# A change to a kernel

A Trainium2 kernel in raw Bass. Each change is traced through the code before it is run; then its result is given, and at the end why.

## The inputs

From the reference program:

~~~python
kernel_name = 'mk_perceiver_d2_seqx_r4_64f019'
~~~

The reference program's inputs, by name, type and shape:

~~~text
x: float32 [16, 64, 256]
ctx_1024: float32 [16, 256, 256]
mask_BxS2_ik0: int32 [16, 256]
L0_xattn_ln_l_w: float32 [256]
L0_xattn_ln_l_b: float32 [256]
L0_xattn_ln_c_w: float32 [256]
L0_xattn_ln_c_b: float32 [256]
L0_xattn_Wq: float32 [256, 1024]
L0_xattn_Wkv: float32 [256, 2048]
L0_xattn_Wo: float32 [1024, 256]
L0_xattn_bo: float32 [256]
L0_attn_wq: float32 [256, 64]
L0_attn_bq: float32 [64]
L0_attn_wqc: float32 [64, 128]
L0_attn_bqc: float32 [128]
L0_attn_wqr: float32 [256, 128]
L0_attn_bqr: float32 [128]
L0_attn_wkv: float32 [256, 64]
L0_attn_bkv: float32 [64]
L0_attn_wkr: float32 [256, 128]
L0_attn_bkr: float32 [128]
L0_attn_wkc: float32 [64, 128]
L0_attn_bkc: float32 [128]
L0_attn_wv: float32 [64, 256]
L0_attn_bv: float32 [256]
L0_attn_wo: float32 [256, 256]
L0_attn_bo: float32 [256]
L0_ffn_ln1_g: float32 [256]
L0_ffn_ln1_b: float32 [256]
L0_ffn_ln2_g: float32 [256]
L0_ffn_ln2_b: float32 [256]
L0_ffn_Wq: float32 [256, 256]
L0_ffn_Wk: float32 [256, 256]
L0_ffn_Wv: float32 [256, 256]
L0_ffn_Wo: float32 [256, 256]
L0_ffn_Wg: float32 [256, 8]
L0_ffn_W1: float32 [8, 256, 1024]
L0_ffn_b1: float32 [8, 1024]
L0_ffn_W2: float32 [8, 1024, 256]
L0_ffn_b2: float32 [8, 256]
L1_xattn_Wq: float32 [256, 256]
L1_xattn_bq: float32 [256]
L1_xattn_Wk: float32 [256, 256]
L1_xattn_bk: float32 [256]
L1_xattn_Wv: float32 [256, 256]
L1_xattn_bv: float32 [256]
L1_xattn_Wo: float32 [256, 256]
L1_xattn_bo: float32 [256]
L1_attn_W_Q: float32 [256, 256]
L1_attn_W_K: float32 [256, 256]
L1_attn_W_V: float32 [256, 256]
L1_attn_W_O: float32 [256, 256]
L1_ffn_k0: bool [512, 1024]
L1_ffn_k1: bool [1024, 1024]
L1_ffn_k2: bool [1024, 256]
L1_ffn_s0: float32 []
L1_ffn_s1: float32 []
L1_ffn_s2: float32 []
~~~

## The kernel

This version passes the check below. Parts that the changes do not touch are left out, as marked.

~~~python
from contextlib import ExitStack
import numpy as np
import concourse.bass as bass
from concourse import mybir
F32 = mybir.dt.float32
F32R = mybir.dt.float32r
BF16 = mybir.dt.bfloat16
U8 = mybir.dt.uint8
U32 = mybir.dt.uint32
I32 = mybir.dt.int32
ALU = mybir.AluOpType
ACT = mybir.ActivationFunctionType
# ... lines 13 to 15 left out
T = B * N // P
KD = D // P
H = 16
INNER = 1024
VW = 66
XVW = 18
# ... lines 22 to 36 left out
def build(nc, a, out):
    with ExitStack() as ctx:
# ... lines 39 to 47 left out
        ps = ctx.enter_context(nc.psum_tensor("ps", [P, 8, 512], F32))
# ... lines 49 to 117 left out
        before = sb("before", [P, P], BF16)
        ones = sb("ones", [P, P], BF16)
# ... lines 120 to 124 left out
        class X0:
            cin = sb("x0cin", [P, 2, 4, D])
            cn = sb("x0cn", [P, 4, D])
            lat = sb("x0lat", [P, D])
# ... lines 129 to 135 left out
            v = sb("x0v", [P, 4, H, VW])
# ... lines 137 to 150 left out
        class SB:
            hT = sb("sa_hT", [P, KD, P])
# ... lines 153 to 156 left out
            v = [sb(f"sa_v{i}", [P, H, XVW]) for i in range(3)]
# ... lines 158 to 161 left out
            rinv = sb("sa_rinv", [P, H])
# ... lines 163 to 202 left out
        class X1:
# ... lines 204 to 209 left out
            v = [sb(f"x1v{i}", [P, 4, H, XVW]) for i in range(2)]
# ... lines 211 to 213 left out
            rinv = sb("x1rinv", [P, H])
# ... lines 215 to 267 left out
        ROW_BASE = {k: i * T for i, k in enumerate(("mla", "ffn", "moe", "x1", "attn", "mlp"))}
        LEAD = 5
        ITEMS = [("mla", _t) for _t in range(LEAD)]
        for _t in range(LEAD, T):
            ITEMS += [("ffn", _t - LEAD), ("mla", _t)]
        LAST_MLA = len(ITEMS) - 1
        ITEMS += [("ffn", _t) for _t in range(T - LEAD, T)] + [("attn", _t) for _t in range(T)]
        SPANS = ((0, 2 * T), (2 * T, 3 * T))
        NEXT = {"mla": "ffn", "ffn": "moe", "attn": "mlp"}
        def is_mla(n):
            return 0 <= n < len(ITEMS) and ITEMS[n][0] == "mla"
        def mla_pair(n):
            return is_mla(n) and is_mla(n + 1)
        def is_ffn(n):
            return 0 <= n < len(ITEMS) and ITEMS[n][0] == "ffn"
        def routed(span, n):
            return span == 0 and n < 2 * T and is_ffn(n)
        ROWS = {(k, _t): n * T + _t for k, n in (("mla", 0), ("mlp", 5)) for _t in range(T)}
        ROWS.update({(NEXT[k], _t): T + n for n, (k, _t) in enumerate(ITEMS[:2 * T])})
        _order = [("x1", 0), ("x1", 1)]
        for _t in range(T):
            _order += [("x1", _t + 2)] * (_t + 2 < T) + [("attn", _t - 1)] * (_t > 0)
        X1_ROWS = {k: 3 * T + n for n, k in enumerate(_order + [("attn", T - 1)])}
        ROWS.update(X1_ROWS)
        _order = [0]
        for _n in range(-2, 2 * T + 2):
            _order += [_n + 3] * (_n + 3 < 2 * T) + [("moe", _n - 2)] * (is_ffn(_n - 2) and _n - 2 < 2 * T)
        ROW_APPLIED = {k: i + 1 for i, k in enumerate(_order)}
        ROW_APPLIED.update({2 * T + _t: 4 * T + _t + 1 for _t in range(T)})
        def row_statistics(dve, src, s, idx):
            dve.wait_ge(rn_rstd, idx + 1)
            dve.sem_inc(dve_go, 1)
            nc.vector.bn_stats(rn_st[:, s, :], src).then_inc(rn_stats, 1)
# ... lines 301 to 327 left out
        class Ring:
            def __init__(self, banks, fills, by_dve, fill, by_act_sem, by_dve_sem, more_by_dve=()):
                self.banks, self.fills, self.fill = banks, fills, fill
# ... lines 331 to 338 left out
            def wait_emptied(self, eng, t, k):
                eng.wait_ge(*self.emptied[self.at[t, k]])
            def wait_filled(self, eng, t, k):
                eng.wait_ge(self.fill, self.at[t, k] + 1)
            def wait_free(self, pe, t, k):
                n = self.at[t, k] - len(self.banks)
                if n >= 0:
                    pe.wait_ge(*self.emptied[n])
        class SA:
            fill = sem("sa_fill")
# ... lines 349 to 361 left out
            exp = sem("sa_exp")
# ... lines 363 to 365 left out
        class C0:
            fill, by_act, by_dve = SA.fill, SA.by_act, SA.by_dve
# ... lines 368 to 372 left out
            ones = sem("c0_ones")
            scores = sem("c0_scores")
            exp = sem("c0_exp")
            clip = sem("c0_clip")
            pv = sem("c0_pv")
# ... lines 378 to 381 left out
        FILLS = [(("x0", 0), k) for k in ("cT0", "cT1", "lat", "q0", "q1") + tuple(f"K{i}" for i in range(4)) + tuple(f"A{g}{par}" for g in range(4) for par in range(2))]
        for t in range(T):
            nxt = t + 1 < T
            FILLS += [(("x0", t), f"v{i}") for i in range(2 * (t > 0), 4)]
            FILLS += [(("x0", t + 1), k) for k in ("cT0", "cT1", "lat") if nxt]
            FILLS += [(("x0", t), f"v{i}") for i in range(4, 8)]
            if nxt:
                FILLS += [(("x0", t + 1), k) for k in ("q0", "q1", "A00", "A01")] + [(("x0", t), "T0")]
                FILLS += [(("x0", t + 1), k) for k in ("A10", "A11", "v0", "A20", "A21")] + [(("x0", t), "T1")]
                FILLS += [(("x0", t + 1), k) for k in ("v1", "A30", "A31")] + [(("x0", t), "y")]
            else:
# ... lines 393 to 406 stand in the diff
            for _n in range(_lo - (0 if _lo else 1), _hi + (1 if _lo else 4)):
                def _at(m, *kinds):
                    return [(m, k) for k in kinds if _lo <= m < _hi]
                def _routed(m, k):
                    return [(m, k)] if routed(_lo, m) else []
                FILLS += _at(_n, "neg")
                FILLS += _at(_n + 2, *(("lat", "rope", "qkc") if is_mla(_n + 2) else ("k", "q"))) + _at(_n - 1, "pv")
                _early = mla_pair(_n + 2)
                FILLS += _routed(_n - 3, "router") + _at(_n + 2, "v") + _at(_n + 3, "hT") * _early + _at(_n - 1, "T", "y")
                FILLS += _at(_n + 3, "hT") * (not _early) + _routed(_n - 2, "mT") + _routed(_n - 3, "rank")
        _more = [(n, "v") for n, (k, _) in enumerate(ITEMS) if k == "mla"] + [(n, k) for n, k in FILLS if k[0] == "A"]
        _more += [(("x1", t), k) for t in range(T) for k in ("cT0", "q", "k1")]
        RS = Ring([ps[:, i, :] for i in range(4)], FILLS, ("cT1", "q1", "K1", "K3", "v1", "v3", "v5", "v7", "T1", "rope", "k", "pv", "y", "router", "rank"),
                  SA.fill, SA.by_act, SA.by_dve, _more)
# ... lines 421 to 423 left out
        def wait_emptied(eng, t, k):
            RS.wait_emptied(eng, ("x0", t), k)
# ... lines 426 to 429 left out
        S_BANK, PV_BANK = (4, 5), 6
        def pe_x0(pe):
            g = X0
            def fill_cT(t, i):
# ... lines 434 to 439 left out
                last.then_inc(C0.fill, 1)
            def fill_lat(t):
                wait_bank(pe, t, "lat")
                dst = bank_of(t, "lat")
                for i in range(KD):
                    last = nc.tensor.transpose(dst[:, i * P:i * P + P], g.lat[:, i * P:i * P + P], ident)
                last.then_inc(C0.fill, 1)
            def fill_q(t, i):
                if i == 0:
                    if t == 0:
                        pe.wait_ge(ld["x0q"], 16)
                    wait_emptied(pe, t, "lat")
# ... lines 452 to 458 left out
                last.then_inc(C0.fill, 1)
            def fill_K(i):
# ... lines 461 to 468 left out
                last.then_inc(C0.fill, 1)
            def fill_A(t, gr):
# ... lines 471 to 480 left out
                for j in range(4):
                    for par in range(2):
# ... lines 483 to 485 left out
                        if j == 3:
                            last.then_inc(C0.fill, 1)
            def fill_v(t, i):
                tok, half = i // 2, i % 2
                if i == 0:
                    pe.wait_ge(C0.cT_lo, t + 1)
                    if t == 0:
                        pe.wait_ge(C0.w_lo, KD)
                wait_bank(pe, t, f"v{i}")
                dst = bank_of(t, f"v{i}")
                hi, lo = g.cT_hi[t % 2], g.cT_lo[t % 2]
                for k in range(KD):
                    for n, (m, w) in enumerate(((hi, g.wv_hi), (hi, g.wv_lo), (lo, g.wv_hi))):
                        last = nc.tensor.matmul(dst, m[:, k, tok * P:tok * P + P], w[:, k, half * 512:half * 512 + 512],
                                                start=(k == 0 and n == 0), stop=(k == KD - 1 and n == 2))
                last.then_inc(C0.fill, 1)
            def scores(t, u):
# ... lines 503 to 506 left out
                if 8 * t + u > 1:
                    pe.wait_ge(C0.exp, 8 * t + u - 1)
# ... lines 509 to 515 left out
            def values(t, pg):
# ... lines 517 to 520 left out
                if pg == 0:
                    if t == 0:
                        pe.wait_ge(C0.ones, 1)
# ... lines 524 to 531 left out
                last.then_inc(C0.pv, 1)
            def fill_T(t, pg):
# ... lines 534 to 538 left out
                last.then_inc(C0.fill, 1)
            def fill_y(t):
                if t == 0:
                    pe.wait_ge(ld["x0o"], 16)
                wait_emptied(pe, t, "T0")
                wait_emptied(pe, t, "T1")
                wait_bank(pe, t, "y")
                for k in range(8):
                    last = nc.tensor.matmul(bank_of(t, "y")[:, 0:D], g.attT[:, k, :], g.wo[:, k, :], start=(k == 0), stop=(k == 7))
                last.then_inc(C0.fill, 1)
# ... lines 549 to 557 left out
            for t in range(T):
                nxt = t + 1 < T
                for i in range(4):
                    if t == 0 or i > 1:
                        fill_v(t, i)
# ... lines 563 to 567 left out
                for i in range(4, 8):
                    fill_v(t, i)
# ... lines 570 to 572 left out
                if nxt:
# ... lines 574 to 579 left out
                    fill_v(t + 1, 0)
                    fill_A(t + 1, 2)
                    fill_T(t, 1)
                    fill_v(t + 1, 1)
                    fill_A(t + 1, 3)
                    fill_y(t)
            return values, fill_T, fill_y
        def act_x0(act):
            g = X0
            def cT(t):
                wait_filled(act, t, "cT0")
                nc.scalar.activation(g.cT[:, 0, :], bank_of(t, "cT0"), ACT.Identity, bias=vec("ln_c_b", 0), scale=vec("ln_c_w", 0)).then_inc(C0.by_act, 1)
            def lat(t):
                wait_filled(act, t, "lat")
                for i in range(KD):
                    last = nc.scalar.activation(g.latT[:, i, :], bank_of(t, "lat")[:, i * P:i * P + P], ACT.Identity,
# ... lines 596 to 609 left out
            def v(t, i):
                wait_filled(act, t, f"v{i}")
                nc.scalar.activation(g.v[:, i // 2, 0:8, 0:64], bank_of(t, f"v{i}").rearrange("p (h d) -> p h d", h=8), ACT.Copy).then_inc(C0.by_act, 1)
            def exp(t, u):
                act.wait_ge(C0.scores, 8 * t + u + 1)
                nc.scalar.activation(g.pT[:, u, :], ps[:, S_BANK[u % 2], :], ACT.Exp, scale=64.0 ** -0.5).then_inc(C0.exp, 1)
# ... lines 616 to 619 left out
            lat(0)
# ... lines 621 to 628 left out
            for t in range(T):
# ... lines 630 to 632 left out
                exp(t, 0)
                exp(t, 1)
                v(t, 2)
                exp(t, 2)
                exp(t, 3)
                if nxt:
                    cT(t + 1)
                    lat(t + 1)
                v(t, 4)
                exp(t, 4)
                exp(t, 5)
                v(t, 6)
                exp(t, 6)
                exp(t, 7)
# ... lines 647 to 665 left out
        def dve_x0(dve):
            g = X0
            def norm(t, part):
                xt = x[:, t, :]
                srcs = [g.cin[:, t % 2, k, :] for k in range(4)] + [xt]
                dsts = [g.cn[:, k, :] for k in range(4)] + [g.lat[:, :]]
# ... lines 672 to 676 left out
                elif part == 2:
                    if t > 0:
                        wait_filled(dve, t - 1, "lat")
                    ln_apply(dve, srcs, dsts, 2 * t)
                    dve.wait_ge(ln_done, 2 * t + 1)
                    ln_statistics(dve, [g.lat[:, :]], 2 * t + 1)
                else:
                    ln_apply(dve, [g.lat[:, :]], [g.lat[:, :]], 2 * t + 1)
            def cT(t):
                wait_filled(dve, t, "cT1")
                nc.vector.tensor_scalar(g.cT[:, 1, :], bank_of(t, "cT1"), vec("ln_c_w", 1), vec("ln_c_b", 1), ALU.mult, ALU.add).then_inc(C0.by_dve, 1)
                wait_emptied(dve, t, "cT0")
                wait_emptied(dve, t, "cT1")
# ... lines 690 to 705 left out
            def v(t, i):
                wait_filled(dve, t, f"v{i}")
                nc.vector.tensor_copy(g.v[:, i // 2, 8:16, 0:64], bank_of(t, f"v{i}").rearrange("p (h d) -> p h d", h=8)).then_inc(C0.by_dve, 1)
            def attend(t, pg):
                n = 2 * t + pg
                dve.wait_ge(C0.pv, n + 1)
                pv = ps[:, PV_BANK:PV_BANK + 2, 0:4 * VW].rearrange("p a (j d) -> p a j d", j=4)
                nc.vector.reciprocal(g.rinv[:, :, :], pv[:, :, :, 64]).then_inc(C0.rinv, 1)
                dve.wait_ge(C0.rinv, n + 1)
                nc.vector.tensor_tensor(g.att[:, 4 * pg:4 * pg + 4, :].rearrange("p j (a d) -> p a j d", a=2), pv[:, :, :, 0:64],
                                        g.rinv[:, :, :].rearrange("p a (j o) -> p a j o", o=1).broadcast_to((P, 2, 4, 64)), ALU.mult).then_inc(C0.att, 1)
# ... lines 717 to 719 left out
            def residual(t):
                xt = x[:, t, :]
                wait_filled(dve, t, "y")
                nc.vector.tensor_tensor(xt, bank_of(t, "y")[:, 0:D], xt, ALU.add).then_inc(C0.by_dve, 1)
                wait_emptied(dve, t, "y")
                nc.vector.tensor_tensor(xt, xt, rows[:, 0, :], ALU.add).then_inc(C0.x_done, 1)
                dve.wait_ge(C0.x_done, t + 1)
                row_statistics(dve, xt, t % 2, ROW_BASE["mla"] + t)
# ... lines 728 to 730 left out
            nc.vector.memset(g.v[:, :, :, 64:VW], 1.0).then_inc(C0.ones, 1)
# ... lines 732 to 743 left out
            for t in range(T):
# ... lines 745 to 760 left out
                attend(t, 0)
                if nxt:
                    q(t + 1)
                    A_lower(t + 1, 0)
                    attend(t, 1)
# ... lines 766 to 770 left out
                    residual(t)
                if t == 1:
                    self_tables(dve)
            return attend, attT, residual
        def pool_x0(pool):
            g = X0
            low, high = float(np.exp(np.float32(-11.0))), float(np.exp(np.float32(11.0)))
            def clip(t, u):
                pool.wait_ge(C0.exp, 8 * t + u + 1)
# ... lines 780 to 784 left out
            nc.gpsimd.memset(ones[:, :], 1.0).then_inc(pool_setup, 1)
            pool.wait_ge(pool_setup, 6)
            nc.gpsimd.affine_select(before[:, :], ones[:, :], [[1, P]], ALU.is_ge, 0.0, base=-1, channel_multiplier=-1).then_inc(pool_setup, 1)
# ... lines 788 to 795 left out
        class C1:
            fill, by_act, by_dve = SA.fill, SA.by_act, SA.by_dve
            w_hi = sem("c1_w_hi")
            w_lo = sem("c1_w_lo")
            ones = sem("c1_ones")
# ... lines 801 to 806 left out
            exp = sem("c1_exp")
# ... lines 808 to 810 left out
        class R1:
            def bank(t, k):
                return RS.bank(("x1", t), k)
            def wait_emptied(eng, t, k):
                RS.wait_emptied(eng, ("x1", t), k)
            def wait_filled(eng, t, k):
                RS.wait_filled(eng, ("x1", t), k)
            def wait_free(pe, t, k):
                RS.wait_free(pe, ("x1", t), k)
        Q1 = ps[:, 4:8, :]
        def pe_x1(pe):
            g = X1
            def fill_cT(t, i):
# ... lines 824 to 828 left out
                last.then_inc(C1.fill, 1)
            def fill_lat(t):
                pe.wait_ge(rn_done, ROW_BASE["x1"] + t + 1)
                R1.wait_free(pe, t, "lat")
                for i in range(KD):
                    last = nc.tensor.transpose(R1.bank(t, "lat")[:, i * P:i * P + P], h[:, i * P:i * P + P], ident)
                last.then_inc(C1.fill, 1)
            def fill_q(t):
                R1.wait_emptied(pe, t, "lat")
# ... lines 838 to 842 left out
                last.then_inc(C1.fill, 1)
            def fill_k(t, i):
                if i == 0:
# ... lines 846 to 848 left out
                    R1.wait_emptied(pe, t, "cT0")
                    R1.wait_emptied(pe, t, "cT1")
# ... lines 851 to 855 left out
                last.then_inc(C1.fill, 1)
            def fill_v(t, i):
                R1.wait_free(pe, t, f"v{i}")
                for j in range(2):
                    tok = 2 * i + j
                    for k in range(KD):
                        for n, (m, w) in enumerate(((g.cT_hi, g.w_hi), (g.cT_hi, g.w_lo), (g.cT_lo, g.w_hi))):
                            last = nc.tensor.matmul(R1.bank(t, f"v{i}")[:, j * D:j * D + D], m[:, k, tok * P:tok * P + P], w[:, k, 1, :],
                                                    start=(k == 0 and n == 0), stop=(k == KD - 1 and n == 2))
                last.then_inc(C1.fill, 1)
            def quad_free(t, b, of_exp):
                if of_exp:
                    pe.wait_ge(C1.max, 2 * t + 2) if b == 0 else pe.wait_ge(C1.exp, 4 * t + 2)
                elif b == 1:
                    pe.wait_ge(C1.max, 2 * t + 1)
                elif t > 0:
                    pe.wait_ge(C1.exp, 4 * t)
            def scores(t, b):
                quad_free(t, b, False)
                if b == 0:
                    R1.wait_emptied(pe, t, "q")
                    R1.wait_emptied(pe, t, "k0")
                    R1.wait_emptied(pe, t, "k1")
# ... lines 879 to 889 left out
            def fill_neg(t, b):
                pe.wait_ge(C1.neg, 2 * t + b + 1)
                R1.wait_free(pe, t, f"neg{b}")
                nc.tensor.transpose(R1.bank(t, f"neg{b}")[:, 0:N].bitcast(BF16), g.neg[b][:, :, :].rearrange("p r c -> p (r c)"), identb[:, :]).then_inc(C1.fill, 1)
            def exponents(t, b):
                R1.wait_emptied(pe, t, f"neg{b}")
                quad_free(t, b, True)
                for kt in range(2):
                    keys = slice(b * S + kt * P, b * S + kt * P + P)
                    for hf in range(2):
                        at0 = (2 * kt + hf) * P
                        for r in range(4):
                            nc.tensor.matmul(Q1[:, r, at0:at0 + P], pick_row[32 * r:32 * r + 32, hf, :], g.negT[b][32 * r:32 * r + 32, :],
                                             start=True, stop=False, skip_group_check=True)
                        for r in range(4):
                            last = nc.tensor.matmul(Q1[:, r, at0:at0 + P], g.kT[t % 2][32 * r:32 * r + 32, hf, keys],
# ... lines 906 to 926 stand in the diff
                for i in range(KD):
                    last = nc.tensor.transpose(R1.bank(t, "T")[:, i * P:i * P + P], g.att[:, i * P:i * P + P], ident)
                last.then_inc(C1.fill, 1)
            def fill_y(t):
                R1.wait_emptied(pe, t, "T")
                R1.wait_free(pe, t, "y")
                for k in range(KD):
                    last = nc.tensor.matmul(R1.bank(t, "y")[:, 0:D], g.attT[:, k, :], xw[:, k, 3, :], start=(k == 0), stop=(k == KD - 1))
                last.then_inc(C1.fill, 1)
            def tiles():
                fill_k(0, 0)
                fill_k(0, 1)
                fill_v(0, 0)
                fill_v(0, 1)
                fill_lat(0)
                fill_q(0)
                for t in range(T - 1):
# ... lines 944 to 964 stand in the diff
                return scores, fill_pv, fill_neg, fill_T, exponents, fill_y
            return fill_cT, tiles
        def act_x1(act):
            g = X1
            def cT_upper(t, i):
                R1.wait_filled(act, t, f"cT{i}")
                if t > 0:
                    R1.wait_filled(act, t - 1, "v1")
                nc.scalar.activation(g.cT_hi[:, i, :], R1.bank(t, f"cT{i}"), ACT.Copy).then_inc(C1.cT_hi, 1)
            def lat(t):
                R1.wait_filled(act, t, "lat")
                nc.scalar.activation(g.latT[:, :, :], R1.bank(t, "lat")[:, 0:D], ACT.Copy).then_inc(C1.by_act, 1)
            def k(t):
                R1.wait_filled(act, t, "k0")
                nc.scalar.activation(g.kT[t % 2][:, 0, :], R1.bank(t, "k0"), ACT.Identity, bias=vec("xbk", 0)).then_inc(C1.by_act, 1)
            def v(t):
                R1.wait_filled(act, t, "v0")
                nc.scalar.activation(g.v[t % 2][:, 0:2, :, 0:16], R1.bank(t, "v0").rearrange("p (k h d) -> p k h d", k=2, d=16), ACT.Copy).then_inc(C1.by_act, 1)
# ... lines 983 to 985 left out
            def exps(t, b):
                act.wait_ge(C1.e_ps, 2 * t + b + 1)
                if t > 0:
                    R1.wait_filled(act, t - 1, "pv")
                for kt in range(2):
                    nc.scalar.activation(g.pT[:, b, kt, :, :, :].rearrange("p r f n -> p r (f n)"), Q1[:, :, kt * S:kt * S + S], ACT.Exp,
                                         bias=maskT[:, 2 * t + b, kt:kt + 1], scale=0.25).then_inc(C1.exp, 1)
# ... lines 993 to 997 left out
            def tiles():
                k(0)
                v(0)
                lat(0)
                for t in range(T - 1):
# ... lines 1003 to 1007 left out
                    lat(t + 1)
# ... lines 1009 to 1015 left out
        def dve_x1(dve):
# ... lines 1017 to 1020 left out
            def norm(t):
                if t > 0:
                    R1.wait_filled(dve, t - 1, "lat")
                row_apply(dve, t, x[:, t, :], [h[:, :]], "x1")
# ... lines 1025 to 1033 left out
            def k(t):
                R1.wait_filled(dve, t, "k1")
                nc.vector.tensor_scalar(g.kT[t % 2][:, 1, :], R1.bank(t, "k1"), vec("xbk", 1), None, ALU.add).then_inc(C1.by_dve, 1)
            def v(t):
                R1.wait_filled(dve, t, "v1")
                nc.vector.tensor_copy(g.v[t % 2][:, 2:4, :, 0:16], R1.bank(t, "v1").rearrange("p (k h d) -> p k h d", k=2, d=16)).then_inc(C1.by_dve, 1)
# ... lines 1040 to 1049 left out
            def attend(t):
                R1.wait_filled(dve, t, "pv")
                if t > 0:
                    R1.wait_filled(dve, t - 1, "T")
                pv = R1.bank(t, "pv")[:, 0:H * XVW].rearrange("p (h d) -> p h d", h=H)
                nc.vector.reciprocal(g.rinv[:, :], pv[:, :, 16]).then_inc(C1.rinv, 1)
                dve.wait_ge(C1.rinv, t + 1)
                nc.vector.tensor_tensor(g.att[:, :].rearrange("p (h d) -> p h d", h=H), pv[:, :, 0:16],
                                        g.rinv[:, :].rearrange("p (h o) -> p h o", o=1).broadcast_to((P, H, 16)), ALU.mult).then_inc(C1.by_dve, 1)
            def residual(t):
                xt = x[:, t, :]
                R1.wait_filled(dve, t, "y")
                nc.vector.tensor_tensor(xt, R1.bank(t, "y")[:, 0:D], xt, ALU.add).then_inc(C1.by_dve, 1)
                R1.wait_emptied(dve, t, "y")
                nc.vector.tensor_tensor(xt, xt, rows[:, 2, :], ALU.add).then_inc(C1.x_done, 1)
                dve.wait_ge(C1.x_done, t + 1)
                idx = X1_ROWS["attn", t]
                row_statistics(dve, xt, idx % 2, idx)
            def combine(t):
                moe_combine(dve, t, X1_ROWS["x1", t])
            def tiles():
# ... lines 1071 to 1073 left out
                    last = nc.vector.memset(g.neg[i][:, :, :], 0.0)
                last.then_inc(C1.ones, 1)
                k(0)
                combine(0)
                v(0)
                norm(0)
                q(0)
                combine(1)
# ... lines 1082 to 1099 stand in the diff
        def pool_x1(pool):
            for t in range(4):
                moe_collect(pool, t)
            for phase, t in X1_ROWS:
                row_rstd(pool, t, X1_ROWS[phase, t] % 2, phase, X1_ROWS[phase, t])
                if phase == "x1" and t + 4 < T:
                    moe_collect(pool, t + 4)
        y_at = ctx_views(a["ctx_1024"])
        def pe_self(pe, span, last):
# ... lines 1109 to 1112 left out
            def fill_hT(n):
                pe.wait_ge(rn_done, ROW_APPLIED[n])
                RS.wait_free(pe, n, "hT")
                for k in range(KD):
                    last = nc.tensor.transpose(RS.bank(n, "hT")[:, k * P:k * P + P], h[:, k * P:k * P + P], ident)
                last.then_inc(SA.fill, 1)
            def fill_lat(n):
                RS.wait_emptied(pe, n, "hT")
                RS.wait_free(pe, n, "lat")
                for k in range(KD):
                    last = nc.tensor.matmul(RS.bank(n, "lat")[:, 0:P], w_mla[:, k, 0:P], g.hT[:, k, :], start=(k == 0), stop=(k == 1))
                last.then_inc(SA.fill, 1)
            def fill_rope(n):
                RS.wait_free(pe, n, "rope")
                for i in range(4):
                    for k in range(KD):
                        last = nc.tensor.matmul(RS.bank(n, "rope")[:, i * P:i * P + P], w_mla[:, k, P + i * P:2 * P + i * P], g.hT[:, k, :],
                                                start=(k == 0), stop=(k == 1))
                last.then_inc(SA.fill, 1)
            def fill_qkc(n):
                RS.wait_emptied(pe, n, "lat")
# ... lines 1134 to 1136 left out
                last.then_inc(SA.fill, 1)
            def fill_qk(n, what):
                if what == "k":
                    RS.wait_emptied(pe, n, "hT")
                RS.wait_free(pe, n, what)
                for i in range(KD):
                    for k in range(KD):
                        last = nc.tensor.matmul(RS.bank(n, what)[:, i * P:i * P + P], square(n)[:, k, "qk".index(what), i * P:i * P + P], g.hT[:, k, :],
                                                start=(k == 0), stop=(k == 1))
                last.then_inc(SA.fill, 1)
            def fill_v(n):
                RS.wait_free(pe, n, "v")
                if ITEMS[n][0] == "mla":
                    last = nc.tensor.matmul(RS.bank(n, "v")[:, 0:D], g.cqkvT[:, :], w_mlac[:, 2 * P:2 * P + D], start=True, stop=True)
                else:
                    for k in range(KD):
                        last = nc.tensor.matmul(RS.bank(n, "v")[:, 0:D], g.hT[:, k, :], square(n)[:, k, 2, :], start=(k == 0), stop=(k == 1))
                last.then_inc(SA.fill, 1)
            def scores(n):
                mla = ITEMS[n][0] == "mla"
                if n > lo + 1:
                    pe.wait_ge(SA.exp, n - 1)
                elif n > lo:
                    pe.wait_ge(SA.max, n)
                elif n > 0:
                    pe.wait_ge(C1.exp, 4 * T)
                else:
                    pe.wait_ge(C0.exp, 8 * T)
# ... lines 1165 to 1182 left out
            def fill_neg(n):
                pe.wait_ge(SA.neg, n + 1)
                RS.wait_free(pe, n, "neg")
                nc.tensor.transpose(RS.bank(n, "neg")[:, 0:N].bitcast(BF16), g.neg[:, :, :].rearrange("p r c -> p (r c)"), identb[:, :]).then_inc(SA.fill, 1)
            def exponents(n):
# ... lines 1188 to 1190 left out
                else:
                    pe.wait_ge(SA.exp, n)
# ... lines 1193 to 1207 left out
            def fill_pv(n, hf):
                if hf == 0:
                    pe.wait_ge(SA.exp, n + 1)
                    RS.wait_emptied(pe, n, "v")
                    RS.wait_free(pe, n, "pv")
                for hd in range(8 * hf, 8 * hf + 8):
                    r, par = hd // 2 % 4, hd % 2
                    for b in range(2):
                        rows_b = slice(64 * b, 64 * b + 64)
                        at_p = hf * P + par * N
                        last = nc.tensor.matmul(RS.bank(n, "pv")[rows_b, hd * XVW:hd * XVW + XVW], g.pT[rows_b, r, at_p:at_p + N], g.v[n % 3][rows_b, hd, :],
                                                start=True, stop=True, skip_group_check=True)
                if hf == 1:
                    last.then_inc(SA.fill, 1)
            def fill_T(n):
                RS.wait_emptied(pe, n, "pv")
                RS.wait_free(pe, n, "T")
                for k in range(KD):
                    last = nc.tensor.transpose(RS.bank(n, "T")[:, k * P:k * P + P], g.att[:, k * P:k * P + P], ident)
                last.then_inc(SA.fill, 1)
            def fill_y(n):
                RS.wait_emptied(pe, n, "T")
                RS.wait_free(pe, n, "y")
                for k in range(KD):
                    w = w_mlao[:, k, :] if ITEMS[n][0] == "mla" else square(n)[:, k, 3, :]
                    last = nc.tensor.matmul(RS.bank(n, "y")[:, 0:D], g.attT[:, k, :], w, start=(k == 0), stop=(k == 1))
                last.then_inc(SA.fill, 1)
            def fill_mT(n):
# ... lines 1236 to 1239 left out
                last.then_inc(SA.fill, 1)
            def fill_router(n):
# ... lines 1242 to 1245 left out
                last.then_inc(SA.fill, 1)
            def fill_rank(n):
# ... lines 1248 to 1252 left out
                if t > 0:
                    nc.tensor.matmul(dst[:, 0:E], ones[:, :], picked_to[:, t - 1, :], start=False, stop=True)
                nc.tensor.matmul(dst[:, E:2 * E], ones[:, :], picked_to[:, t, :], start=True, stop=True, skip_group_check=True).then_inc(SA.fill, 1)
            pe.wait_ge(SA.ready, span + 1)
            if span == 0:
# ... lines 1258 to 1263 left out
                fill_hT(lo)
# ... lines 1265 to 1267 left out
                x0_values(T - 1, 1)
                fill_qkc(lo)
                fill_v(lo)
                x0_T(T - 1, 1)
                fill_hT(lo + 1)
                x0_y(T - 1)
            else:
# ... lines 1275 to 1300 stand in the diff
                here, ahead, front, back = lo <= n < hi, lo <= n + 1 < hi, n + 2 < hi, lo <= n - 1 < hi
                if here:
                    fill_neg(n)
                if is_mla(n + 2):
                    fill_lat(n + 2)
                    if ahead:
                        scores(n + 1)
                    fill_rope(n + 2)
                    if back:
                        fill_pv(n - 1, 0)
                    fill_qkc(n + 2)
                    if back:
                        fill_pv(n - 1, 1)
                else:
                    if ahead:
                        scores(n + 1)
                    if front:
                        fill_qk(n + 2, "k")
                    if back:
                        fill_pv(n - 1, 0)
                    if front:
                        fill_qk(n + 2, "q")
                    if back:
                        fill_pv(n - 1, 1)
                if routed(span, n - 3):
                    fill_router(n - 3)
                if front:
                    fill_v(n + 2)
                early = mla_pair(n + 2)
                if early:
                    fill_hT(n + 3)
# ... lines 1332 to 1335 left out
                if back:
                    fill_y(n - 1)
                if not early and n + 3 < hi:
                    fill_hT(n + 3)
# ... lines 1340 to 1343 left out
        def act_self(act, span, last):
            lo, hi = SPANS[span]
            g = SB
            def hT(n):
                RS.wait_filled(act, n, "hT")
                bank = RS.bank(n, "hT")
                if ITEMS[n][0] == "ffn":
                    for k in range(KD):
                        last = nc.scalar.activation(g.hT[:, k, :], bank[:, k * P:k * P + P], ACT.Identity, bias=vec("ln1_b", k), scale=vec("ln1_g", k))
                else:
                    last = nc.scalar.activation(g.hT[:, :, :], bank[:, 0:D].rearrange("p (k n) -> p k n", k=KD), ACT.Copy)
                last.then_inc(SA.by_act, 1)
            def lat(n):
                RS.wait_filled(act, n, "lat")
                nc.scalar.activation(g.cqkvT[:, :], RS.bank(n, "lat")[:, 0:P], ACT.Gelu, bias=vec("bqkv")).then_inc(SA.by_act, 1)
# ... lines 1359 to 1376 left out
            def v(n):
                RS.wait_filled(act, n, "v")
                nc.scalar.activation(g.v[n % 3][:, :, 0:16], RS.bank(n, "v")[:, 0:D].rearrange("p (h d) -> p h d", h=H), ACT.Copy).then_inc(SA.by_act, 1)
# ... lines 1380 to 1382 left out
            def exps(n):
                act.wait_ge(SA.e_ps, n + 1)
                nc.scalar.activation(g.pT[:, :, :], QS[:, :, 0:D], ACT.Exp, scale=0.25).then_inc(SA.exp, 1)
# ... lines 1386 to 1399 left out
            if span == 0:
                act.wait_ge(SA.tables, 2)
                hT(lo)
                last(T - 1)
                lat(lo)
                qkc(lo)
                rope(lo)
                hT(lo + 1)
            else:
# ... lines 1409 to 1411 left out
                hT(lo)
                x1_neg(t, 0)
                x1_attT(t - 1)
                q(lo)
                x1_neg(t, 1)
                x1_exps(t, 0)
                v(lo)
# ... lines 1419 to 1426 stand in the diff
                if here:
                    neg(n)
                if is_mla(n + 2):
                    lat(n + 2)
                    qkc(n + 2)
                    rope(n + 2)
                    if mla_pair(n + 2):
                        hT(n + 3)
# ... lines 1435 to 1442 left out
                if n + 3 < hi and not mla_pair(n + 2):
                    hT(n + 3)
# ... lines 1445 to 1452 left out
        def dve_self(dve, span, last):
            lo, hi = SPANS[span]
            g = SB
            def norm(n):
                stage, t = ITEMS[n]
                if n > lo:
                    RS.wait_filled(dve, n - 1, "hT")
# ... lines 1460 to 1469 left out
            def v(n):
                RS.wait_filled(dve, n, "v")
                nc.vector.tensor_copy(g.v[n % 3][:, :, 0:16], RS.bank(n, "v")[:, 0:D].rearrange("p (h d) -> p h d", h=H)).then_inc(SA.by_dve, 1)
            def k(n):
                RS.wait_filled(dve, n, "k")
                nc.vector.tensor_copy(g.kT[n % 3][:, :, :], RS.bank(n, "k")[:, 0:D].rearrange("p (k n) -> p k n", k=KD)).then_inc(SA.by_dve, 1)
# ... lines 1476 to 1484 left out
            def attend(n):
                RS.wait_filled(dve, n, "pv")
                if n > lo:
                    RS.wait_filled(dve, n - 1, "T")
                pv = RS.bank(n, "pv")[:, 0:H * XVW].rearrange("p (h d) -> p h d", h=H)
                nc.vector.reciprocal(g.rinv[:, :], pv[:, :, 16]).then_inc(SA.rinv, 1)
                dve.wait_ge(SA.rinv, n + 1)
                nc.vector.tensor_tensor(g.att[:, :].rearrange("p (h d) -> p h d", h=H), pv[:, :, 0:16],
                                        g.rinv[:, :].rearrange("p (h o) -> p h o", o=1).broadcast_to((P, H, 16)), ALU.mult).then_inc(SA.by_dve, 1)
            def residual(n):
                stage, t = ITEMS[n]
                dst = u[:, t, :] if stage == "ffn" else x[:, t, :]
                RS.wait_filled(dve, n, "y")
                if stage == "mla":
                    dve.wait_ge(SA.x_bias, t + 1)
                nc.vector.tensor_tensor(dst, RS.bank(n, "y")[:, 0:D], dst, ALU.add).then_inc(SA.by_dve, 1)
                RS.wait_emptied(dve, n, "y")
                idx = ROWS[NEXT[stage], t]
                row_statistics(dve, dst, idx % 2, idx)
# ... lines 1504 to 1510 left out
            if span == 1:
                R1.wait_filled(dve, T - 1, "lat")
# ... lines 1513 to 1516 left out
                rotate(lo)
                x0_attend(T - 1, 1)
                v(lo)
                norm(lo + 1)
                x0_attT(T - 1)
                x0_residual(T - 1)
            else:
# ... lines 1524 to 1533 stand in the diff
                maximum(lo)
                norm(lo + 2)
                x1_residual(t)
            for n in range(lo - (1, 0)[span], hi + (4, 1)[span]):
                ahead, front, back = lo <= n + 1 < hi, n + 2 < hi, lo <= n - 1 < hi
                if ahead:
                    maximum(n + 1)
                if is_mla(n + 2):
# ... lines 1542 to 1546 left out
                if back:
                    attend(n - 1)
# ... lines 1549 to 1556 left out
                if back:
                    residual(n - 1)
# ... lines 1559 to 1601 left out
        class MO:
# ... lines 1603 to 1609 left out
            exp = sem("mo_exp")
# ... lines 1611 to 1635 left out
        for _t in range(T):
            ROUTE.update({(_t, k): len(ROUTE) + i + 1 for i, k in enumerate(ROUTE_TILE)})
        ROUTE.update({(T, k): len(ROUTE) + i + 1 for i, k in enumerate(ROUTE_END)})
        TOP = {(_t, k): 3 * _t + i + 1 for _t in range(T) for i, k in enumerate(("top", "topf", "pick"))}
# ... lines 1640 to 1819 left out
        def act_moe(act, x1_cT):
            act.wait_ge(MO.route, ROUTE[T, "diff"])
            nc.scalar.activation(gexp[:, :], gexp[:, :], ACT.Exp).then_inc(MO.exp, 1)
# ... lines 1823 to 1875 left out
        def dve_moe(dve, x1_cT):
# ... lines 1877 to 1899 left out
            def gates():
                dve.wait_ge(MO.exp, 1)
# ... lines 1902 to 2111 left out
        def _(sp):
# ... lines 2113 to 2205 left out
            for t in range(2, T):
                R1.wait_filled(sp, t - 2, "cT1")
# ... lines 2208 to 2236 left out
        def _(act):
# ... lines 2238 to 2242 left out
            x1 = x1_tiles()
            act_self(act, 1, x1)
            act_ff(act)
        @block.vector
        def _(dve):
# ... lines 2248 to 2260 left out
            x1 = x1_tiles()
            dve_self(dve, 1, x1)
            dve_ff(dve)
        @block.tensor
        def _(pe):
# ... lines 2266 to 2270 left out
            x1 = x1_tiles()
            pe_self(pe, 1, x1)
# ... lines 2273 to 2275 left out
def _tables(i):
# ... lines 2277 to 2288 left out
    half = lambda v: np.concatenate([v[64:], v[:64]])
    vecs = {"ln_l_w": i["L0_xattn_ln_l_w"], "ln_l_b": i["L0_xattn_ln_l_b"], "ln_c_w": i["L0_xattn_ln_c_w"], "ln_c_b": i["L0_xattn_ln_c_b"],
            "bqkv": np.concatenate([i["L0_attn_bq"], i["L0_attn_bkv"]]), "bqc": i["L0_attn_bqc"], "bkc": i["L0_attn_bkc"],
            "bqr": i["L0_attn_bqr"], "bqs": half(i["L0_attn_bqr"]), "bkr": i["L0_attn_bkr"], "bks": half(i["L0_attn_bkr"]),
# ... lines 2293 to 2317 left out
~~~

## The check

Each version is built for the chip and then run in the instruction-level simulator with its race detector on. The run must end, and the outputs must be finite and agree with the reference within bounds. A version can fail by a data race, a semaphore race, a deadlock, NaN or inf, wrong values, a read of memory that it has not written, or a refusal by the build. The simulator fills memory that was never written with NaN and refuses most reads of bytes that still belong to an earlier tile. The race detector takes semaphore waits and drains, with what follows from them, as order. Queue order serves between TensorE's matmuls and transposes, except in the row-tile case below; on another engine it does not order a compute instruction's write after an earlier compute instruction's read, whatever the distance. It also counts as data races, when nothing orders them, two engines on one PSUM bank and 32-partition quadrant, reads included; two matmuls from different row tiles of one tiling mode into one bank and quadrant; and two Pool instructions in which different Q7 cores both read or both write the same 16 partitions, the cores being counted from each operand's start partition. A wait on an engine's compute instruction covers its earlier compute instructions. Most reads of SBUF or PSUM bytes last written under another tensor's name are refused, padding included.

## Change 1, to the kernel above

~~~diff
--- before.py
+++ after.py
@@ -393,14 +393,13 @@
                 FILLS += [(0, "hT"), (("x0", t), "T0"), (0, "lat"), (0, "rope"), (0, "qkc"), (0, "v"), (("x0", t), "T1"), (1, "hT"), (("x0", t), "y")]
         X1_FILLS = [(("x1", 0), k) for k in ("cT0", "cT1", "k0", "k1", "v0", "v1", "lat", "q")]
         for t in range(T - 1):
-            X1_FILLS += [(("x1", t - 1), "pv")] * (t > 0) + [(("x1", t + 1), "cT0"), (("x1", t + 1), "cT1"), (("x1", t), "neg0")]
-            X1_FILLS += [(("x1", t - 1), "T")] * (t > 0) + [(("x1", t + 1), "lat"), (("x1", t + 1), "k0"), (("x1", t), "neg1")]
-            X1_FILLS += [(("x1", t + 1), "k1"), (("x1", t + 1), "q")] + [(("x1", t - 1), "y")] * (t > 0)
-            X1_FILLS += [(("x1", t + 1), "v0"), (("x1", t + 1), "v1")]
+            X1_FILLS += [(("x1", t + 1), "cT0"), (("x1", t + 1), "cT1")] + [(("x1", t - 1), "pv")] * (t > 0) + [(("x1", t), "neg0")]
+            X1_FILLS += [(("x1", t - 1), "T")] * (t > 0) + [(("x1", t + 1), "lat"), (("x1", t + 1), "k0")] + [(("x1", t - 1), "y")] * (t > 0)
+            X1_FILLS += [(("x1", t), "neg1"), (("x1", t + 1), "k1"), (("x1", t + 1), "q"), (("x1", t + 1), "v0"), (("x1", t + 1), "v1")]
         _lo = 2 * T
-        X1_FILLS += [(("x1", T - 2), "pv"), (_lo, "hT"), (("x1", T - 1), "neg0"), (("x1", T - 2), "T"), (_lo, "k"), (_lo, "q"), (("x1", T - 1), "neg1"),
-                     (_lo, "v"), (_lo + 1, "hT"), (("x1", T - 2), "y"), (_lo + 1, "k"), (_lo + 1, "q"), (("x1", T - 1), "pv"), (("x1", T - 1), "T"),
-                     (_lo + 1, "v"), (("x1", T - 1), "y"), (_lo + 2, "hT")]
+        X1_FILLS += [(_lo, "hT"), (_lo, "k"), (("x1", T - 2), "pv"), (("x1", T - 1), "neg0"), (("x1", T - 2), "T"), (_lo, "q"), (("x1", T - 2), "y"),
+                     (("x1", T - 1), "neg1"), (_lo, "v"), (_lo + 1, "hT"), (_lo + 1, "k"), (_lo + 1, "q"), (("x1", T - 1), "pv"), (_lo + 1, "v"),
+                     (("x1", T - 1), "T"), (("x1", T - 1), "y"), (_lo + 2, "hT")]
         for _lo, _hi in SPANS:
             if _lo:
                 FILLS += X1_FILLS
@@ -906,21 +905,23 @@
                                                     g.qbd[t % 2][32 * r:32 * r + 32, hf, b, :, :].rearrange("p a n -> p (a n)"),
                                                     start=False, stop=True, skip_group_check=True)
                 last.then_inc(C1.e_ps, 1)
-            def fill_pv(t):
-                pe.wait_ge(C1.exp, 4 * t + 4)
-                if t == 0:
-                    pe.wait_ge(C1.ones, 1)
-                R1.wait_emptied(pe, t, "v0")
-                R1.wait_emptied(pe, t, "v1")
-                R1.wait_free(pe, t, "pv")
-                for hd in range(H):
+            def fill_pv(t, half):
+                if half == 0:
+                    pe.wait_ge(C1.exp, 4 * t + 4)
+                    if t == 0:
+                        pe.wait_ge(C1.ones, 1)
+                    R1.wait_emptied(pe, t, "v0")
+                    R1.wait_emptied(pe, t, "v1")
+                    R1.wait_free(pe, t, "pv")
+                for hd in range(8 * half, 8 * half + 8):
                     hf, r, par = hd // 8, hd // 2 % 4, hd % 2
                     for kt in range(2):
                         for b in range(2):
                             last = nc.tensor.matmul(R1.bank(t, "pv")[64 * b:64 * b + 64, hd * XVW:hd * XVW + XVW],
                                                     g.pT[:, b, kt, r, hf, par * N:par * N + N], g.v[t % 2][:, 2 * b + kt, hd, :],
                                                     start=(kt == 0), stop=(kt == 1), skip_group_check=True)
-                last.then_inc(C1.fill, 1)
+                if half == 1:
+                    last.then_inc(C1.fill, 1)
             def fill_T(t):
                 R1.wait_emptied(pe, t, "pv")
                 R1.wait_free(pe, t, "T")
@@ -944,21 +945,23 @@
                     old = t > 0
                     scores(t, 0)
                     if old:
-                        fill_pv(t - 1)
+                        fill_pv(t - 1, 0)
                     fill_cT(t + 1, 0)
                     fill_cT(t + 1, 1)
+                    if old:
+                        fill_pv(t - 1, 1)
                     scores(t, 1)
                     fill_neg(t, 0)
                     if old:
                         fill_T(t - 1)
                     fill_lat(t + 1)
                     fill_k(t + 1, 0)
+                    if old:
+                        fill_y(t - 1)
                     fill_neg(t, 1)
                     exponents(t, 0)
                     fill_k(t + 1, 1)
                     fill_q(t + 1)
-                    if old:
-                        fill_y(t - 1)
                     exponents(t, 1)
                     fill_v(t + 1, 0)
                     fill_v(t + 1, 1)
@@ -1082,18 +1085,18 @@
                 dve.wait_ge(C1.ones, 1)
                 for t in range(T - 1):
                     maximum(t, 0)
-                    if t > 0:
-                        attend(t - 1)
                     norm(t + 1)
                     cT_lower(t + 1, 0)
                     cT_lower(t + 1, 1)
+                    if t > 0:
+                        attend(t - 1)
                     maximum(t, 1)
+                    if t > 0:
+                        residual(t - 1)
                     if t + 2 < T:
                         combine(t + 2)
                     k(t + 1)
                     q(t + 1)
-                    if t > 0:
-                        residual(t - 1)
                     v(t + 1)
                 return maximum, attend, residual
             return cT_lower, tiles
@@ -1275,26 +1278,28 @@
                 pe.wait_ge(ld["sq1"], 64)
                 x1_scores, x1_pv, x1_neg, x1_T, x1_exponents, x1_y = last
                 t = T - 1
+                fill_hT(lo)
                 x1_scores(t, 0)
-                x1_pv(t - 1)
-                fill_hT(lo)
+                x1_pv(t - 1, 0)
+                fill_qk(lo, "k")
+                x1_pv(t - 1, 1)
                 x1_scores(t, 1)
                 x1_neg(t, 0)
                 x1_T(t - 1)
-                fill_qk(lo, "k")
                 fill_qk(lo, "q")
+                x1_y(t - 1)
                 x1_neg(t, 1)
                 x1_exponents(t, 0)
                 fill_v(lo)
                 fill_hT(lo + 1)
-                x1_y(t - 1)
+                fill_qk(lo + 1, "k")
                 x1_exponents(t, 1)
-                fill_qk(lo + 1, "k")
                 fill_qk(lo + 1, "q")
-                x1_pv(t)
+                x1_pv(t, 0)
+                fill_v(lo + 1)
+                x1_pv(t, 1)
                 scores(lo)
                 x1_T(t)
-                fill_v(lo + 1)
                 x1_y(t)
                 fill_hT(lo + 2)
             for n in range(lo - (1, 0)[span], hi + (4, 1)[span]):
@@ -1419,8 +1424,8 @@
                 hT(lo + 1)
                 x1_exps(t, 1)
                 q(lo + 1)
+                v(lo + 1)
                 x1_attT(t)
-                v(lo + 1)
                 hT(lo + 2)
             for n in range(lo - (1, 0)[span], hi + (2, 1)[span]):
                 here, front, back = lo <= n < hi, n + 2 < hi, lo <= n - 1 < hi
@@ -1524,10 +1529,10 @@
                 x1_maximum, x1_attend, x1_residual = last
                 t = T - 1
                 x1_maximum(t, 0)
+                k(lo)
                 x1_attend(t - 1)
                 x1_maximum(t, 1)
                 norm(lo + 1)
-                k(lo)
                 x1_residual(t - 1)
                 k(lo + 1)
                 x1_attend(t)
~~~

### Trace

Step 1. The hunks, in order.
- X1_FILLS: the ring order of the x1 fills is rewritten (pv after cT0/cT1, y before neg1). The tail into span 1 is rewritten too. This touches ring indices, the four banks and the `at` counts.
- `fill_pv(t, half)`: split in two, with waits in half 0 and the `C1.fill` increment in half 1.
- PE x1 loop: the pv halves straddle the cT fills, and y moves before neg1.
- DVE x1 loop: attend comes after cT_lower, and residual comes before combine.
- PE span 1 prologue: a new order with split pv.
- ACT span 1 prologue: `v(lo+1)` before `x1_attT(t)`.
- DVE span 1 prologue: `k(lo)` before `x1_attend(t-1)`.

Step 2. Does the fill count in the x1 loop follow X1_FILLS? `wait_filled` waits for `self.at[t, k] + 1`, so PE increments must come in list order. For t=1 the list is cT0(2), cT1(2), pv(0), neg0(1), T(0), lat(2), k0(2), y(0), neg1(1), k1(2), q(2), v0(2), v1(2). PE issues pv half 0 without an increment, then cT0, cT1, pv half 1 with its increment, neg0, T, lat, k0, y, neg1, k1, q, v0, v1. The two orders agree. At t=0 the pv, T and y entries drop out of both. At t=T-2 the pattern is that of t=1.

Step 3. Is the bank for pv free when half 0 writes ahead of cT0? In k1, q, v0, v1, cT0, cT1, pv, four back from pv is v0 of the previous load. `R1.wait_free(pe, t, "pv")` sits in half 0 and waits for that bank. cT0 and cT1 take the banks of k1 and q, so the early half shares no bank with them. Each column pair starts and stops on its own, and the transposes between go elsewhere.

Step 4. Does the DVE emptying count follow the list? The DVE entries of x1 are cT0, cT1, pv, y, k1, q, v1. The new DVE order is cT_lower 0 and 1, attend, residual, k, q, v, which agrees. The ACT entries neg0, T, lat, k0, neg1, v0 keep their old relative order, so the omitted ACT lines need no change for it.

Step 5. Do the new ring waits close a cycle? y waits for neg0, neg1 for T, k1 for lat, q for k0, v0 for y, v1 for neg1. k0 waits for pv(t-1), emptied by attend, whose pv fill PE has already issued. y needs T emptied by ACT. The residual needs y, which lies after lat(t+1) and k0(t+1). Those need `norm(t + 1)` and cT_lower, both now earlier on DVE. No cycle appears among the printed ring waits.

Step 6. What else does moving the residual ahead of combine reorder? Both use row statistics: `moe_combine(dve, t, X1_ROWS["x1", t])` takes a row index, and residual ends in `row_statistics(dve, xt, idx % 2, idx)` with `X1_ROWS["attn", t]`. The table is untouched: `[("x1", _t + 2)] * (_t + 2 < T) + [("attn", _t - 1)] * (_t > 0)`. It gives x1 0, x1 1, x1 2, x1 3, attn 0, x1 4, attn 1, so offsets from 3T are 0, 1, 2, 3, 4, 5, 6. Old DVE order at t=1 was combine(3), index 3T+3, then residual(0), index 3T+4. The new order is residual(0), index 3T+4, then combine(3), index 3T+3. Pool still walks `for phase, t in X1_ROWS`, serving 3T+3 first. T is at least 4, since Pool collects four tiles, so t=1 is in the loop with t+2 < T.

Step 7. What does the swap do? `row_statistics` waits with `dve.wait_ge(rn_rstd, idx + 1)`, then `bn_stats` increments `rn_stats` by one. At residual(0), 3T+3 rows (3T to 3T+2 included) have had statistics, so its own makes 3T+4. In-order code would have 3T+5 at index 3T+4. If `rn_rstd` has one starting increment, the first wait (3T+5) needs row 3T+3 served, whose statistics DVE has not issued: DVE hangs there. If it has two, as two slots suggest, the wait passes with row 3T+2 served. The statistics must then be aggregated, and the Vector page of the Trainium skill says that the DRAIN after every DVE op does not make a same-engine read after write safe. A DVE wait on `rn_stats` for idx+1 = 3T+5 would see only 3T+4 for ever, since the missing increment belongs to combine(3), later on the same queue. The lines after `bn_stats` (301 onward) are left out, so the exact second wait is not visible. Were it on Pool instead, Pool would read slot (3T+3)%2 while combine(3) rewrites it, which is a race.

Step 8. Span 1 PE against the list tail. PE: hT(lo), pv half 0, k(lo), pv half 1, neg0, T, q(lo), y, neg1, v(lo), hT(lo+1), k(lo+1), q(lo+1). The list agrees to there. Next PE issues `x1_pv(t, 0)`, `fill_v(lo + 1)`, `x1_pv(t, 1)`, so v(lo+1) increments before pv(T-1). The list has `(("x1", T - 1), "pv"), (_lo + 1, "v")`. `x1_attend(t)` waits for at[pv]+1, which the v fill meets, while half 1 is still being written. DVE then reads a bank that PE writes, unordered: a second fault, a data race.

Step 9. The other prologue changes. DVE order k(lo), pv, y, k(lo+1), pv agrees with the list. ACT order v(lo+1) then T(T-1) also agrees. `norm(lo+1)` stays ahead of hT(lo+1)'s use.

Step 10. Two faults stand. The row-order inversion is met first, at t=1 of the x1 loop, well before span 1. Its likeliest form is DVE stopping at a count that only its own later instruction can raise, with Pool and PE stopping behind it. The pv/v inversion in span 1 would be a data race if the run got that far, as would the row inversion under another form of the hidden lines. The forecast is a deadlock, with a data race as the alternative.

Verdict before the run: it deadlocks (chance of passing: 3 in 100).

### Result

The version deadlocked.

~~~text
DeadlockException: Deadlock detected!
simulate(): machine quiescent with 7 timeline(s) still parked — deadlock:
  Core 0: DVE waits for an instruction of its own.
  The program has branches, so an instruction said to be still to come may never run.
  Core 0: DVE is stuck at I-5294 (EventSemaphore, just before kernel.py:303): rn_stats (Sem139) is 28 and must be >= 29. DVE I-5303 (BNStats, kernel.py:300) would add 1, but comes 5 instructions after this wait, on the same engine; 19 more instructions would add to it.
  Core 0: PL is stuck at I-1253 (TensorTensor, kernel.py:307): rn_aggr (Sem140) is 27 and must be >= 28. DVE I-5295 (BNStatsAggregate, kernel.py:303) would add 1, but comes 1 instruction after I-5294, where DVE is stuck; 20 more instructions would add to it.
  Core 0: PE is stuck at I-12607 (EventSemaphore, just before kernel.py:883): sa_by_dve (Sem148) is 216 and must be >= 218. DVE I-5308 (TensorScalarPtr, kernel.py:1039) would add 1, but comes 8 instructions after I-5294, where DVE is stuck; 65 more instructions would add to it.
  Core 0: ACT is stuck at I-2666 (EventSemaphore, just before kernel.py:976): sa_fill (Sem146) is 387 and must be >= 388. PE I-12665 (Matmult, kernel.py:827) would add 1, but comes 55 instructions after I-12607, where PE is stuck; 136 more instructions would add to it.
  Core 0: SP is stuck at I-559 (DMACopy, kernel.py:2123): sa_fill (Sem146) is 387 and must be >= 389. PE I-12665 (Matmult, kernel.py:827) would add 1, but comes 55 instructions after I-12607, where PE is stuck; 136 more instructions would add to it.
~~~

## Trying a fix

Step 7 found it. With T = 8, DVE's rn_stats 28 against 29 is residual(0) at index 28; BNStats I-5303 is combine(3)'s. PL's rn_aggr 27 against 28 stands behind it. X1_ROWS must follow DVE's new order. Step 8's inverted pv and v entries are mended too.

~~~diff
--- before.py
+++ after.py
@@ -287,5 +287,5 @@
         _order = [("x1", 0), ("x1", 1)]
         for _t in range(T):
-            _order += [("x1", _t + 2)] * (_t + 2 < T) + [("attn", _t - 1)] * (_t > 0)
+            _order += [("attn", _t - 1)] * (_t > 0) + [("x1", _t + 2)] * (_t + 2 < T)
         X1_ROWS = {k: 3 * T + n for n, k in enumerate(_order + [("attn", T - 1)])}
         ROWS.update(X1_ROWS)
@@ -399,5 +399,5 @@
         _lo = 2 * T
         X1_FILLS += [(_lo, "hT"), (_lo, "k"), (("x1", T - 2), "pv"), (("x1", T - 1), "neg0"), (("x1", T - 2), "T"), (_lo, "q"), (("x1", T - 2), "y"),
-                     (("x1", T - 1), "neg1"), (_lo, "v"), (_lo + 1, "hT"), (_lo + 1, "k"), (_lo + 1, "q"), (("x1", T - 1), "pv"), (_lo + 1, "v"),
+                     (("x1", T - 1), "neg1"), (_lo, "v"), (_lo + 1, "hT"), (_lo + 1, "k"), (_lo + 1, "q"), (_lo + 1, "v"), (("x1", T - 1), "pv"),
                      (("x1", T - 1), "T"), (("x1", T - 1), "y"), (_lo + 2, "hT")]
         for _lo, _hi in SPANS:
~~~

DVE and Pool then take attn 0 at index 27 and x1 3 at 28, and every later pair likewise. In span 1 the list matches PE's increments; pv takes the bank of hT(lo + 1) and v(lo + 1) that of v(lo), both emptied by ACT before PE needs them. ACT's and DVE's own orders keep their counts. The risk is a left-out line that assumes the old row index, or a hidden buffer hazard around the split pv. Chance of passing: 85 in 100.

The patched version passed the check.

The patched version passes, though it was not run on a chip. The first hunk cures the deadlock: `X1_ROWS` now numbers rows as DVE issues them, adds no wait and gives nothing up of the change. The pass shows the second hunk compatible with it, but no run tested that hunk alone, so the race of step 8 stays a reading of the code. That BNStats I-5303 belongs to `combine(3)` is likely rather than shown, as the body of `moe_combine` is left out.

## Why change 1 failed

The deciding rule comes from the code and the message: a wait cannot be met by a later increment on its own queue. In the starting kernel DVE ran `combine(t + 2)` before `residual(t - 1)`, which matched the order of `X1_ROWS`. A chip would hang too, since the Trainium skill's hang page names unsatisfiable semaphore waits as a cause.

The trace in hindsight. The forecast of a deadlock was right, and steps 6 and 7 decided it: the unrolled table was set against DVE's count.

Step 7 rested on left-out lines for the aggregate's wait and for the start of `rn_rstd`. The result settles both as far as needed: the `rn_rstd` wait passed, and the aggregate's wait is on DVE.

Step 8's second fault follows from the printed code, but no run reached it: PE fills `v(lo + 1)` before `x1_pv(t, 1)`, while the list had `pv` first. The patched version does not have it, as its list puts `(_lo + 1, "v")` before `(("x1", T - 1), "pv")`.

To carry over. When a change reorders producers that wait on a shared counter by a precomputed index, unroll the index table and compare it with the new issue order on that engine. Do the same for a fill list whose counts stand for issue order.
